# A change to a kernel

A Trainium2 kernel in Tile for eight cores. Each change is traced through the code before it is run; then its result is given, and at the end why.

## The inputs

From the reference program:

~~~python
kernel_name = 'mk_adaln_ffn_d1_seqx_r4_bf0c65'
~~~

The reference program's inputs, by name, type and shape, before any split over the cores:

~~~text
x: bfloat16 [32, 64, 1024]
cond_128: bfloat16 [32, 128]
fside_S_0: bfloat16 [64]
L0_cond_weight: bfloat16 [64, 16, 9]
L0_cond_c_weight: bfloat16 [64, 128]
L0_ffn_A_w: bfloat16 [512, 1024]
L0_ffn_B_w: bfloat16 [1024, 512]
L0_ffn_Wq_w: bfloat16 [16, 1024]
L0_ffn_keys: bfloat16 [64, 16]
~~~

## The kernel

This version passes the check below.

~~~python
import concourse.bass as bass
import concourse.tile as tile
from concourse import mybir
from concourse.libnrt import PhysicalAddress, logical_to_physical_core_id
from concourse.kernels.custom_comms.operand import get_peer_info
from concourse.masks import make_identity
BF = mybir.dt.bfloat16
F16 = mybir.dt.float16
F32 = mybir.dt.float32
I32 = mybir.dt.int32
ALU = mybir.AluOpType
ACTF = mybir.ActivationFunctionType
ET = mybir.EngineType
R = 8
NB = 4
L = 1024
HS = 2.0 ** -6
MS = 2.0 ** 8
XW = L + 8
NP = 4
N_WARM = 5
def input_shard_spec():
    ranks = ("core_a", "core_b", "hbm")
    return {"x": (ranks, None, None), "cond_128": (ranks, None), "L0_ffn_B_w": (ranks, None)}
def kernel(tc, ins, outs):
    nc = tc.nc
    x, cond, bias = ins["x"], ins["cond_128"], ins["fside_S_0"]
    cw, ccw = ins["L0_cond_weight"], ins["L0_cond_c_weight"]
    A, B = ins["L0_ffn_A_w"], ins["L0_ffn_B_w"]
    Wq, keys = ins["L0_ffn_Wq_w"], ins["L0_ffn_keys"]
    out = outs[0]
    with (
        tc.sbuf_pool(name="consts", bufs=1) as cp,
        tc.sbuf_pool(name="work", bufs=2) as wp,
        tc.psum_pool(name="ps", bufs=1) as pp,
        tc.manual_schedule(engines={ET.PE, ET.SP, ET.Activation, ET.DVE}),
    ):
        xc = [cp.tile([128, 2, XW], BF, name=f"xc{i}") for i in range(2)]
        w_sb = cp.tile([64, 144], BF, name="w_sb")
        a_d = [cp.tile([128, 4, 256], BF, name=f"a_d{r}") for r in range(2)]
        Ad = A[:, :].rearrange("(a i r) (k f) -> k r i a f", i=32, r=4, k=4)
        a_sb = cp.tile([128, 2, 1024], BF, name="a_sb")
        Av = A[:, :].rearrange("(p rr) d -> p rr d", rr=4)
        nc.sync.dma_start(w_sb[:], cw[:, :, :].rearrange("o c k -> o (c k)"))
        for xt in xc:
            nc.vector.memset(xt[:, :, 0:4], 0.0)
            nc.vector.memset(xt[:, :, L + 3:XW], 0.0)
        ones = cp.tile([128, 128], BF, name="ones")
        nc.vector.memset(ones[:], 1.0)
        dummy = cp.tile([128, 512], BF, name="dummy")
        nc.vector.memset(dummy[:], 0.0)
        tiny = cp.tile([1, 1], F32, name="tiny")
        nc.scalar.activation(tiny[:], ones[0:1, 0:1], ACTF.Exp)
        xv = x[:, :, :].rearrange("n c l -> c n l")
        def load_x(n0, t):
            nc.sync.dma_start(xc[n0 // 2][t:128:2, :, 4 - t:4 - t + L], xv[:, n0:n0 + 2, :])
        b_sb = cp.tile([128, 64], BF, name="b_sb")
        nc.vector.memset(b_sb[:], 0.0)
        cc_sb = cp.tile([68, 128], BF, name="cc_sb")
        keys_sb = cp.tile([64, 16], BF, name="keys_sb")
        wq_sb = cp.tile([16, 1024], BF, name="wq_sb")
        bw_sb = cp.tile([128, 512], BF, name="bw_sb")
        xr = cp.tile([128, 2, 1024], BF, name="xr")
        xrv = x[:, :, :].rearrange("(t n) c l -> (n c) t l", t=2)
        load_x(0, 0)
        load_x(0, 1)
        nc.sync.dma_start(cc_sb[0:64, :], ccw[:, :])
        nc.sync.dma_start(keys_sb[:], keys[:, :])
        nc.sync.dma_start(bw_sb[:], B[:, :])
        nc.sync.dma_start(a_sb[:, 0, :], Av[:, 2, :])
        nc.sync.dma_start(a_sb[:, 1, :], Av[:, 3, :])
        def load_d(r):
            for k in range(4):
                nc.sync.dma_start(a_d[r][32 * k:32 * k + 32], Ad[k, r])
        load_d(0)
        load_d(1)
        load_x(2, 0)
        load_x(2, 1)
        nc.sync.dma_start(xr[:, 0, :], xrv[:, 0, :])
        ident = cp.tile([128, 128], BF, name="ident")
        make_identity(nc, ident[:])
        nc.gpsimd.dma_start(cc_sb[64:68, :], cond[:, :])
        nc.gpsimd.dma_start(b_sb[0:1, :], bias[:].unsqueeze(0))
        nc.gpsimd.dma_start(wq_sb[:], Wq[:, :])
        w4 = cp.tile([64, 10, 16, 2], BF, name="w4")
        nc.vector.memset(w4[:, 0, :, 0], 0.0)
        nc.vector.memset(w4[:, 9, :, 1], 0.0)
        wv = w_sb[:].rearrange("o (c k) -> o k c", k=9)
        nc.vector.tensor_scalar_mul(w4[:, 1:10, :, 0], wv, HS)
        nc.vector.tensor_scalar_mul(w4[:, 0:9, :, 1], wv, HS)
        def warm(k, nm, tag):
            t = pp.tile([128, 512], F32, name=nm, tag=tag)
            for i in range(k):
                nc.tensor.matmul(t[:], lhsT=dummy[:, 0:128], rhs=dummy[:], start=True, stop=True)
        ht = cp.tile([128, 8, NB * 64], F16, name="ht")
        cb = cp.tile([128, 64], F16, name="cb")
        def conv_tiles():
            return [pp.tile([128, 2, 8, 16], F32, name=f"cv{g}", tag=f"C{g}") for g in range(4)]
        def conv(ps, n0, n, first=False):
            for i, s in enumerate([2, 4, 0, 6, -2, 8, -4, 10]):
                q0, q1 = max(0, 2 - s), min(7, 11 - s)
                for g in range(4):
                    r = slice(g * 32, (g + 1) * 32)
                    nc.tensor.matmul(
                        ps[g][:, n, q0:q1 + 1, :].rearrange("m q o -> m (q o)"),
                        lhsT=xc[n0 // 2][r, n, s + 4:s + 5 + 8 * 127:8],
                        rhs=vr[r, s - 2 + q0:s - 1 + q1, :],
                        start=(first and i == 0), stop=False, skip_group_check=True,
                        tile_position=(g * 32, 0),
                    )
        def conv_bias(ps, n0, n, first):
            for g in range(4):
                r = slice(g * 32, (g + 1) * 32)
                k = g * 32 + n0 + n
                nc.tensor.matmul(
                    ps[g][:, n], lhsT=ident[r, k:k + 1].to_broadcast([32, 128]),
                    rhs=cb[r, g * 16:(g + 1) * 16].unsqueeze(1).to_broadcast([32, 8, 16]),
                    start=first, stop=True, skip_group_check=True, tile_position=(g * 32, 0),
                )
        def conv_evac(ps, n0, g, eng):
            dst = ht[:, :, n0 * 64:(n0 + 2) * 64].rearrange("m q (n o) -> m n q o", n=2)
            eng(dst[:, :, :, g * 16:(g + 1) * 16], ps[g][:])
        atp = [cp.tile([128, 8, 128], BF, name=f"atp{r}") for r in range(2)]
        atd = [[cp.tile([128, 128, 2], BF, name=f"atd{r}{u}") for u in range(4)] for r in range(2)]
        bt = cp.tile([128, R, 4, 128], BF, name="bt")
        bm = cp.tile([128, 4, 128], BF, name="bm")
        a32 = [a[:].rearrange("p a f -> p (a f)").bitcast(I32).rearrange(
            "p (b m u) -> p u b m", b=4, u=4) for a in a_d]
        def tr_d(r, u):
            nc.vector.transpose(
                atd[r][u][:].rearrange("m j e -> m (j e)").bitcast(I32), a32[r][:, u])
        bv = bw_sb[:].rearrange("o (j r) -> o r j", r=4)
        av = a_sb[:].rearrange("j r (m p) -> j r p m", p=8)
        def tr_a(r, tag):
            tp = pp.tile([128, 8, 128], BF, name="tp", tag=tag)
            for q in range(8):
                nc.tensor.transpose(tp[:, q, :], av[:, r, 7 - q, :], ident[:])
            return tp
        def ev_a(r, tp, eng):
            eng(atp[r][:], tp[:])
        def tr_b():
            tp = pp.tile([128, 4, 128], BF, name="tpb", tag="T0")
            for r in range(4):
                nc.tensor.transpose(tp[:, r, :], bv[:, r, :], ident[:])
            return tp
        act, dve = nc.scalar.copy, nc.vector.tensor_copy
        zg = cp.tile([128, 4, NB * 64], BF, name="zg")
        y = cp.tile([128, 2, NP, 256], BF, name="y")
        ybuf = cp.tile([128, R - 1, 2, NP, 256], BF, name="ybuf")
        def scores(t):
            tok = slice(t * 128, (t + 1) * 128)
            sc = pp.tile([128, 64], F32, name="sc", tag="G")
            for q in range(8):
                nc.tensor.matmul(sc[:], lhsT=ht[:, q, tok], rhs=mt[:, q, :],
                                 start=(q == 0), stop=(q == 7))
            return sc
        class Router:
            def __init__(self, sc, fill=lambda: None):
                self.sc = sc
                self.m1 = wp.tile([128, 8], F32, name="m1")
                nc.vector.max(self.m1[:], sc[:])
                fill()
                self.nm = wp.tile([128, 1], F32, name="nm")
                self.s1 = wp.tile([128, 64], F32, name="s1")
                nc.vector.tensor_scalar_mul(self.nm[:], self.m1[:, 0:1], -1.0 / (HS * MS))
                nc.vector.match_replace(self.s1[:], self.m1[:], sc[:], -3.0e38)
            def exp(self):
                self.e1 = wp.tile([128, 64], F32, name="e1")
                nc.scalar.activation(self.e1[:], self.sc[:], ACTF.Exp, bias=self.nm[:],
                                     scale=1.0 / (HS * MS))
            def top(self, fill=lambda: None):
                self.m2 = wp.tile([128, 8], F32, name="m2")
                nc.vector.max(self.m2[:], self.s1[:])
                fill()
                self.s2 = wp.tile([128, 64], F32, name="s2")
                nc.vector.match_replace(self.s2[:], self.m2[:], self.s1[:], -3.0e38)
            def gates(self):
                self.g = wp.tile([128, 64, 2], BF, name="g")
                self.gs = wp.tile([128, 1], F32, name="gs")
                nc.vector.scalar_tensor_tensor(
                    out=self.g[:], in0=self.s2[:].unsqueeze(2).to_broadcast([128, 64, 2]),
                    scalar=-3.0e38, in1=self.e1[:].unsqueeze(2).to_broadcast([128, 64, 2]),
                    op0=ALU.is_le, op1=ALU.mult, accum_out=self.gs[:],
                )
            def recip(self):
                self.rs = wp.tile([128, 1], F32, name="rs")
                nc.vector.reciprocal(self.rs[:], self.gs[:])
        def z_tiles(tags):
            return [pp.tile([128, k, 128], F32, name=f"zp{i}", tag=tag)
                    for i, (tag, k) in enumerate(zip(tags, (2, 1, 1)))]
        def ffn_p(t, z, r):
            for q in range(8):
                nc.tensor.matmul(z[0][:, r, :], lhsT=atp[r][:, q, :],
                                 rhs=ht[:, q, t * 128:(t + 1) * 128],
                                 start=(q == 0), stop=(q == 7))
        def ffn_d(t, z, r, us=range(4)):
            for u in us:
                for e in range(2):
                    nc.tensor.matmul(
                        z[1 + r][:, 0, :], lhsT=atd[r][u][:, :, e],
                        rhs=ht[:, 7 - 2 * u - e, t * 128:(t + 1) * 128],
                        start=(u == 0 and e == 0), stop=(u == 3 and e == 1),
                    )
        def expand(r, tag, eng=nc.scalar.mul):
            gp = pp.tile([128, 128], F32, name="gp", tag=tag)
            nc.tensor.matmul(gp[:], lhsT=r.g[:].rearrange("k e r -> k (e r)"), rhs=ident[:],
                             start=True, stop=True)
            r.gs2 = wp.tile([128, 128], F32, name="gs2")
            eng(r.gs2[:], gp[:], 4.0 / HS)
        def gating(t, z, r, i):
            tok = slice(t * 128, (t + 1) * 128)
            r0, k = [(2, 2), (0, 1), (1, 1)][i]
            nc.vector.tensor_tensor(
                out=zg[:, r0:r0 + k, tok], in0=z[i][:],
                in1=r.gs2[:].unsqueeze(1).to_broadcast([128, k, 128]), op=ALU.mult,
            )
        def ffn_out(t, h, tag):
            tok = slice(t * 128, (t + 1) * 128)
            op = pp.tile([128, 256], F32, name="op", tag=tag)
            for nb in (2, 3, 0, 1):
                nc.tensor.matmul(
                    op[:], lhsT=zg[:, nb, tok],
                    rhs=bt[:, 2 * h:2 * h + 2, nb, :],
                    start=(nb == 2), stop=(nb == 1),
                )
            return op
        def y_evac(t, h, op, r):
            nc.vector.scalar_tensor_tensor(
                out=y[:, t, h, :], in0=op[:], scalar=r.rs[:],
                in1=xr[:, t, h * 256:(h + 1) * 256], op0=ALU.mult, op1=ALU.add,
            )
        warm(N_WARM, "warm0", "G")
        vr = cp.tile([128, 10, 16], BF, name="vr")
        vps = pp.tile([128, 10, 16], F32, name="vps", tag="T1")
        for j in range(10):
            for g in range(4):
                nc.tensor.matmul(
                    vps[g * 32:(g + 1) * 32, j, :],
                    lhsT=w4[:, j].rearrange("o c t -> o (c t)"),
                    rhs=ident[0:64, g * 16:(g + 1) * 16], start=True, stop=True,
                    skip_group_check=True, tile_position=(0, g * 32),
                )
        nc.vector.tensor_copy(vr[:], vps[:])
        ctp = pp.tile([128, 128], BF, name="ctp", tag="Z")
        warm(2, "warm1", "G")
        nc.tensor.transpose(ctp[:, 0:68], cc_sb[:], ident[0:68, 0:68])
        ct = cp.tile([128, 64], BF, name="ct")
        cd = cp.tile([128, 4, 32], BF, name="cd")
        nc.vector.memset(cd[:], 0.0)
        nc.vector.tensor_copy(cd[:, :, 0:NB], ctp[:, 64:68].unsqueeze(1).to_broadcast([128, 4, NB]))
        nc.scalar.copy(ct[:], ctp[:, 0:64])
        ktp = pp.tile([128, 128], BF, name="ktp", tag="G")
        nc.tensor.transpose(ktp[0:16, 0:64], keys_sb[:], ident[0:64, 0:64])
        kt = cp.tile([16, 64], BF, name="kt")
        nc.scalar.mul(kt[:], ktp[0:16, 0:64], MS)
        cv = conv_tiles()
        conv(cv, 0, 0, True)
        cbp = pp.tile([128, 64], F32, name="cbp", tag="Z")
        nc.tensor.matmul(cbp[:], lhsT=cd[:].rearrange("k g n -> k (g n)"), rhs=ct[:],
                         start=True, stop=False)
        nc.tensor.matmul(cbp[:], lhsT=ones[:], rhs=b_sb[:], start=False, stop=True)
        nc.scalar.mul(cb[:], cbp[:], HS)
        b_tp = tr_b()
        nc.scalar.copy(bm[:], b_tp[:])
        with tc.collective(replica_groups=[list(range(R))], shared_outs=[bt[:]], sems=1,
                           stream="weights") as bc:
            (recv,) = bc.sems
            inc = bc.remote_dma_broadcast_einops(
                bt[:].rearrange("j r q o -> j r (q o)"), bm[:].rearrange("j q o -> j (q o)"),
                remote_sem=recv, repeat="R p f -> S p R f")
            bc.wait_inc(recv, inc, acquire=[bt[:]])
        conv(cv, 0, 1)
        for n in range(2):
            conv_bias(cv, 0, n, False)
        conv_evac(cv, 0, 0, act)
        for g in range(1, 4):
            conv_evac(cv, 0, g, dve)
        mtp = pp.tile([128, 8, 64], F32, name="mtp", tag="G")
        wqv = wq_sb[:].rearrange("r (m p) -> r p m", p=8)
        for q in range(8):
            nc.tensor.matmul(mtp[:, q, :], lhsT=wqv[:, 7 - q, :], rhs=kt[:], start=True, stop=True)
        mt = cp.tile([128, 8, 64], F16, name="mt")
        nc.scalar.copy(mt[:], mtp[:])
        a0 = tr_a(0, "T0")
        a1 = tr_a(1, "T1")
        ev_a(0, a0, act)
        ev_a(1, a1, act)
        sc = scores(0)
        for u in range(3):
            tr_d(0, u)
        z = z_tiles(["Z", "C1", "G"])
        ffn_d(0, z, 0, (0, 1, 2))
        r0 = Router(sc, lambda: tr_d(0, 3))
        r0.exp()
        r0.top(lambda: tr_d(1, 0))
        tr_d(1, 1)
        r0.gates()
        tr_d(1, 2)
        tr_d(1, 3)
        r0.recip()
        ffn_p(0, z, 0)
        ffn_d(0, z, 0, (3,))
        ffn_p(0, z, 1)
        expand(r0, "C0")
        ffn_d(0, z, 1)
        for i in range(3):
            gating(0, z, r0, i)
        op = ffn_out(0, 0, "T0")
        y_evac(0, 0, op, r0)
        nc.vector.memset(xr[0:1, 1, 0:1], 0.0)
        nc.sync.dma_start(xr[:, 1, :], xrv[:, 1, :])
        op = ffn_out(0, 1, "T1")
        y_evac(0, 1, op, r0)
        cv = conv_tiles()
        for n in range(2):
            conv_bias(cv, 2, n, n == 0)
            conv(cv, 2, n)
        conv_evac(cv, 2, 0, act)
        conv_evac(cv, 2, 2, dve)
        conv_evac(cv, 2, 1, act)
        conv_evac(cv, 2, 3, dve)
        op = ffn_out(0, 2, "T0")
        y_evac(0, 2, op, r0)
        op = ffn_out(0, 3, "T1")
        r1 = Router(scores(1))
        y_evac(0, 3, op, r0)
        r1.exp()
        r1.top()
        r1.gates()
        r1.recip()
        z = z_tiles(["C0", "C1", "C2"])
        ffn_p(1, z, 0)
        ffn_p(1, z, 1)
        ffn_d(1, z, 0)
        expand(r1, "C3")
        ffn_d(1, z, 1)
        for i in range(3):
            gating(1, z, r1, i)
        for h in range(NP):
            op = ffn_out(1, h, ["Z", "T0", "T1", "G"][h])
            y_evac(1, h, op, r1)
        with tc.collective(
            replica_groups=[list(range(R))], shared_outs=[ybuf[:]], sems=4 * NP
        ) as cc:
            ov = out[:, :, :].rearrange(
                "(r t n) c (h l) -> t h (n c) r l", r=R, t=2, h=NP)
            for arm in tc.SwitchCoreId([ET.Pool, ET.SP], n=128):
                rank = arm.logical % R
                base = arm.logical - rank
                pas = [
                    PhysicalAddress.from_phys(
                        logical_to_physical_core_id(base + r, arm.node_id_4, trn_type="TRN2"),
                        node_id=arm.node_id_4)
                    for r in range(R)
                ]
                peers = [get_peer_info(pas[r], pas[0]) for r in range(R)]
                near = [r for r in range(1, R) if peers[r].peer_dma_mask == 0xFFFF]
                far = [r for r in range(1, R) if peers[r].peer_dma_mask != 0xFFFF]
                pieces = [(t, h) for t in range(2) for h in range(NP)]
                if rank:
                    peer = peers[rank]
                    for i, (t, h) in enumerate(pieces):
                        cc.remote_dma(
                            ybuf[:, rank - 1, t, h, :], y[:, t, h, :],
                            remote_sem=cc.sems[2 * i + (rank in far)],
                            pid=peer.peer_pid, routing_id=peer.peer_routing_id,
                            dma_engine_mask=peer.peer_dma_mask,
                        )
                else:
                    cc.wait_entry_barrier(synchronizes=[ybuf[:]])
                    def own(i):
                        t, h = pieces[i]
                        k = 2
                        nc.sync.dma_start(ov[t, h:h + k, :, 0, :].rearrange("h p l -> p h l"),
                                          y[:, t, h:h + k, :])
                    def theirs(i, k, grp):
                        t, h = pieces[i]
                        total = sum(bin(peers[r].peer_dma_mask).count("1") for r in grp)
                        cc.wait_inc(cc.sems[2 * i + k], total,
                                    acquire=[ybuf[:, r - 1, t, h, :] for r in grp])
                        lo = 0
                        for j in range(1, len(grp) + 1):
                            if j == len(grp) or grp[j] != grp[j - 1] + 1:
                                a, b = grp[lo], grp[j - 1] + 1
                                nc.sync.dma_start(ov[t, h, :, a:b, :], ybuf[:, a - 1:b - 1, t, h, :])
                                lo = j
                    for step in ("o0 o2 n0 f0 n1 f1 n2 f2 n3 f3 o4 n4 f4 n5 f5 "
                                 "n6 f6 o6 n7 f7").split():
                        i = int(step[1])
                        if step[0] == "o":
                            own(i)
                        elif step[0] == "n":
                            theirs(i, 0, near)
                        else:
                            theirs(i, 1, far)
~~~

## The check

Each version is built for the chip and then run in the instruction-level simulator with its race detector on. The run must end, and the outputs must be finite and agree with the reference within bounds. A version can fail by a data race, a semaphore race, a deadlock, NaN or inf, wrong values, a read of memory that it has not written, or a refusal by the build. The simulator fills memory that was never written with NaN and refuses most reads of bytes that still belong to an earlier tile. Tile gives a tile its slot at its first write; tiles of one tag take their slots in the order in which the code first writes them, while other ready work may be reordered; a deadlock over slots is found when the kernel is built.

## Change 1, to the kernel above

~~~diff
--- before.py
+++ after.py
@@ -21,7 +21,7 @@
 N_WARM = 5
 def input_shard_spec():
     ranks = ("core_a", "core_b", "hbm")
-    return {"x": (ranks, None, None), "cond_128": (ranks, None), "L0_ffn_B_w": (ranks, None)}
+    return {"x": (ranks, None, None), "cond_128": (ranks, None)}
 def kernel(tc, ins, outs):
     nc = tc.nc
     x, cond, bias = ins["x"], ins["cond_128"], ins["fside_S_0"]
@@ -66,22 +66,25 @@
         load_x(0, 1)
         nc.sync.dma_start(cc_sb[0:64, :], ccw[:, :])
         nc.sync.dma_start(keys_sb[:], keys[:, :])
-        nc.sync.dma_start(bw_sb[:], B[:, :])
         nc.sync.dma_start(a_sb[:, 0, :], Av[:, 2, :])
-        nc.sync.dma_start(a_sb[:, 1, :], Av[:, 3, :])
-        def load_d(r):
-            for k in range(4):
-                nc.sync.dma_start(a_d[r][32 * k:32 * k + 32], Ad[k, r])
-        load_d(0)
-        load_d(1)
+        for k in range(8):
+            if k == 2:
+                nc.sync.dma_start(a_sb[:, 1, :], Av[:, 3, :])
+            nc.sync.dma_start(a_d[k // 4][32 * (k % 4):32 * (k % 4) + 32], Ad[k % 4, k // 4])
+        nc.sync.dma_start(xr[:, 0, 0:512], xrv[:, 0, 0:512])
         load_x(2, 0)
         load_x(2, 1)
-        nc.sync.dma_start(xr[:, 0, :], xrv[:, 0, :])
+        nc.sync.dma_start(xr[:, 0, 512:], xrv[:, 0, 512:])
         ident = cp.tile([128, 128], BF, name="ident")
         make_identity(nc, ident[:])
         nc.gpsimd.dma_start(cc_sb[64:68, :], cond[:, :])
         nc.gpsimd.dma_start(b_sb[0:1, :], bias[:].unsqueeze(0))
         nc.gpsimd.dma_start(wq_sb[:], Wq[:, :])
+        pid = nc.gpsimd.partition_id()
+        nc.gpsimd.dma_start(
+            bw_sb[:].rearrange("(h i) n -> h i n", h=NP),
+            B[:, :].rearrange("(h r i) n -> h r i n", r=R, i=32)[:, bass.ds(pid, 1), :, :]
+            .rearrange("h r i n -> h (r i) n"))
         w4 = cp.tile([64, 10, 16, 2], BF, name="w4")
         nc.vector.memset(w4[:, 0, :, 0], 0.0)
         nc.vector.memset(w4[:, 9, :, 1], 0.0)
@@ -122,8 +125,8 @@
             eng(dst[:, :, :, g * 16:(g + 1) * 16], ps[g][:])
         atp = [cp.tile([128, 8, 128], BF, name=f"atp{r}") for r in range(2)]
         atd = [[cp.tile([128, 128, 2], BF, name=f"atd{r}{u}") for u in range(4)] for r in range(2)]
-        bt = cp.tile([128, R, 4, 128], BF, name="bt")
-        bm = cp.tile([128, 4, 128], BF, name="bm")
+        bt = [cp.tile([128, R, 4, 2, 32], BF, name=f"bt{t}") for t in range(2)]
+        bm = [cp.tile([128, 4, 64], BF, name=f"bm{t}") for t in range(2)]
         a32 = [a[:].rearrange("p a f -> p (a f)").bitcast(I32).rearrange(
             "p (b m u) -> p u b m", b=4, u=4) for a in a_d]
         def tr_d(r, u):
@@ -220,7 +223,7 @@
             for nb in (2, 3, 0, 1):
                 nc.tensor.matmul(
                     op[:], lhsT=zg[:, nb, tok],
-                    rhs=bt[:, 2 * h:2 * h + 2, nb, :],
+                    rhs=bt[h // 2][:, :, nb, h % 2, :],
                     start=(nb == 2), stop=(nb == 1),
                 )
             return op
@@ -260,15 +263,6 @@
                          start=True, stop=False)
         nc.tensor.matmul(cbp[:], lhsT=ones[:], rhs=b_sb[:], start=False, stop=True)
         nc.scalar.mul(cb[:], cbp[:], HS)
-        b_tp = tr_b()
-        nc.scalar.copy(bm[:], b_tp[:])
-        with tc.collective(replica_groups=[list(range(R))], shared_outs=[bt[:]], sems=1,
-                           stream="weights") as bc:
-            (recv,) = bc.sems
-            inc = bc.remote_dma_broadcast_einops(
-                bt[:].rearrange("j r q o -> j r (q o)"), bm[:].rearrange("j q o -> j (q o)"),
-                remote_sem=recv, repeat="R p f -> S p R f")
-            bc.wait_inc(recv, inc, acquire=[bt[:]])
         conv(cv, 0, 1)
         for n in range(2):
             conv_bias(cv, 0, n, False)
@@ -281,7 +275,19 @@
             nc.tensor.matmul(mtp[:, q, :], lhsT=wqv[:, 7 - q, :], rhs=kt[:], start=True, stop=True)
         mt = cp.tile([128, 8, 64], F16, name="mt")
         nc.scalar.copy(mt[:], mtp[:])
-        a0 = tr_a(0, "T0")
+        b_tp = tr_b()
+        def share_b(t):
+            nc.scalar.copy(bm[t][:], b_tp[:, :, 64 * t:64 * t + 64])
+            with tc.collective(replica_groups=[list(range(R))], shared_outs=[bt[t][:]], sems=1,
+                               stream=f"weights{t}") as bc:
+                (recv,) = bc.sems
+                inc = bc.remote_dma_broadcast_einops(
+                    bt[t][:].rearrange("j r q h i -> j r (q h i)"),
+                    bm[t][:].rearrange("j q o -> j (q o)"),
+                    remote_sem=recv, repeat="R p f -> S p R f")
+                bc.wait_inc(recv, inc, acquire=[bt[t][:]])
+        share_b(0)
+        a0 = tr_a(0, "Z")
         a1 = tr_a(1, "T1")
         ev_a(0, a0, act)
         ev_a(1, a1, act)
@@ -298,6 +304,7 @@
         tr_d(1, 2)
         tr_d(1, 3)
         r0.recip()
+        share_b(1)
         ffn_p(0, z, 0)
         ffn_d(0, z, 0, (3,))
         ffn_p(0, z, 1)
~~~

### Trace

1. The diff, hunk by hunk.
 - Shard spec: `L0_ffn_B_w` drops out, so each core holds all of B.
 - Loads: the old `bw_sb` load goes; `a_sb`/`a_d` loads are interleaved in one loop; `xr[:, 0, :]` is loaded in halves 0:512 and 512:.
 - Pool: `partition_id()`, then a DMA into `bw_sb` from B indexed with `bass.ds(pid, 1)`.
 - `bt`, `bm`: each becomes a list of two tiles, `[128,8,4,2,32]` and `[128,4,64]`.
 - `ffn_out`: the rhs becomes `bt[h // 2][:, :, nb, h % 2, :]`.
 - The broadcast block before `conv(cv, 0, 1)` is removed.
 - `tr_b()` (tag T0) now follows `mt`; `share_b(0)` follows it; `a0` moves from T0 to Z.
 - `share_b(1)` is placed after `r0.recip()`.

2. SP loads. The loop at k=0 loads `a_d[0][0:32]` from `Ad[0,0]`; k=2 first loads `a_sb[:,1]`, then `a_d[0][64:96]` from `Ad[2,0]`; k=4 gives `a_d[1][0:32]` from `Ad[0,1]`; k=7 gives `a_d[1][96:128]` from `Ad[3,1]`. These are the eight pairs of the old `load_d`, each once. The `xr` halves cover columns 0 to 1023, and `y_evac(0, h)` reads 256h to 256h+255, so every read has a writer under the same name. Tile waits on each DMA separately, so the new order carries no hidden data dependency.

3. Which rows of B does core p now hold? The old shard was 128 rows of 512 on eight cores, so B has 1024 rows. `(h r i)` with h=4, r=8, i=32 is 4*8*32 = 1024. After `ds(pid,1)` the source is [4,1,32,512]; `h (r i) n` gives [4,32,512], with h stepping 256 rows. Partition 32h+i receives row 256h+32p+i. For p=0, partition 32 holds row 256; for p=7, partition 127 holds row 1023, the last, so the index stays in bounds for pid 0 to 7.

4. Is the destination `bw_sb[:].rearrange("(h i) n -> h i n", h=NP)` legal for a DMA? Its dims are [32 rows,4], [1 row,32], [1,512]: the second dim steps whole partitions. The Trainium skill, on DMA, warns that an SBUF-side pattern whose non-leading dim steps whole partitions builds and runs but mis-addresses, because the partition comes from dim 0 alone. Its example is `(k p) f -> p k f`, where the partition dims are in another order.
 Here the order is kept: 32 trips of one row followed by the next h are exactly 128 consecutive rows, so the same pattern is [row,128],[1,512], with partition in dim 0. The same skill page lets source and destination be judged by their own dims when engines are chosen. Whether the builder folds the two dims is not in the printed lines. Read flat, the bytes are right; unfolded on the chip they would go wrong. The point stays open as the main risk.

5. Pool details. `pid` is read on `nc.gpsimd` and used by a `nc.gpsimd` DMA, so the register belongs to its engine. Both sides are BF, so there is no cast. The load stands after `make_identity` and three small loads, none of which waits on PE. That pid equals the slot number in the broadcast is checked next.

6. Layout through the transpose. `tr_b` gives `tpb[j, r, o]` with o = 32h+i. `share_b(0)` copies o 0:64 (h=0,1), `share_b(1)` copies 64:128 (h=2,3): [128,4,64] into [128,4,64]. The broadcast source is 4*64 = 256 elements; the destination `j r (q h i)` is 8 x 256, with 256 = 4*2*32. So `bt[t][j, R, q, h%2, i]` holds output row 256h+32R+i.
 For h=0, rhs `bt[0][:, :, nb, 0, :]` is [128,8,32], 256 columns in the order 32R+i. For h=3, `bt[1][..., 1, :]` gives rows 768+32R+i. The old rhs `2h:2h+2` gave rows 256h to 256h+255 in the same order. Slot R comes from core R as before, and the output arms use `arm.logical % R`; with pid the same rank, the columns agree. How `partition_id` is numbered is not printed.

7. Removed block. Its `wait_inc` acquired `bt[:]` before `ffn_out`. Each new block has its own `recv`, increment total and `acquire=[bt[t][:]]`. `ffn_out(0,0)` reads `bt[0]` and `ffn_out(0,2)` reads `bt[1]`; both shares stand earlier in the code. The remote data in `bt` has only the acquire to order it against PE reads. The stream names differ and the semaphores are separate, so one arrival cannot satisfy the other's wait.

8. Could T0 deadlock? The T0 order is b_tp, then op of `ffn_out(0,0)`. b_tp is released after the second ACT copy. ACT order: mt, bm[0], `ev_a(0)`, `ev_a(1)`, `r0.exp`, bm[1], the `expand` mul. The exp needs `sc` and `nm`; PE wrote `sc` before these and DVE computes `nm` from it. None needs T0's next tile. PE reaches `ffn_out` only after `expand`, so the copy can finish.

9. Could Z deadlock or overlap? The Z order is ctp, cbp, a0, z[0], then op of `ffn_out(1,0)`. ctp is read by DVE and ACT early; cbp by `nc.scalar.mul(cb[:]...)`, before a0's first transpose in code; a0 by `ev_a(0)`. `ffn_p(0,z,0)` writes z[0] after that. a0 is 8*128*2 = 2048 bytes, one bank. Tags C0–C3, G, T0, T1, Z still make 8 banks. T1 runs vps, a1, op.

10. PSUM bank conflicts: b_tp sits in T0 alone, written by PE and later read by ACT twice; the next T0 writer follows its release. Its transposes are 128 even columns, so the two-slot writes stay aligned.

11. Peers: every core issues both shares at the same program point, and no step before a share depends on a peer's later share. `ffn_out(0,0)` on one core waits for eight sends of half 0, and none of these depends on `ffn_out`. No cycle appears.

12. SBUF: two `bt` tiles of 4096 bytes replace one of 8192; two `bm` of 512 replace one of 1024. There is no growth.

13. Weighing: mapping, tags, waits and shapes all close. The riskiest new access is the split-partition `bw_sb` destination with its runtime source; what favours it is that `(h i)` in order is one uniform run of 128 partitions, with 128 rows delivered to 128 rows. A refusal or misplaced rows there would be the first fault. The forecast is a pass, with that reservation.

Verdict before the run: it passes the check (chance of passing: 66 in 100).

### Result

The version read memory that it had not written, or went out of bounds.

~~~text
concourse.bass_interp.WorkerFailure: Worker process crashed during simulation: 1 (exit code 1), 2 (exit code 1), 3 (exit code 1), 4 (exit code 1), 5 (exit code 1), 6 (exit code 1), 7 (exit code 1), 8 (exit code 1)
Worker 1 raised ValueError: bw_sb_127: access pattern [[16384, 4], [1, 16384]] at element offset 0, with 2-byte elements, spans bytes [0, 32768) of each partition, counted from the tensor's first byte there, but the tensor's bytes there are [0, 1024). On trn2 a run past the end does not wrap into the next partition: it lands on whatever is allocated after the tensor in the same one. Keep the access inside the tensor, or allocate one tensor that covers the whole range
(The other workers' errors are in this exception's `raised`, and on stderr.)
~~~

## Trying a fix

Step 4 named this access. The message's `[16384, 4]` is 32 rows of 512, the `h` step of `(h i) n -> h i n`; `[1, 16384]` is `i` and `n` run together, 32768 bytes against the 1024 of a `bw_sb` row. Each `h` gets its own DMA, partitions in dim 0.

~~~diff
--- before.py
+++ after.py
@@ -82,8 +82,9 @@
         nc.gpsimd.dma_start(wq_sb[:], Wq[:, :])
         pid = nc.gpsimd.partition_id()
-        nc.gpsimd.dma_start(
-            bw_sb[:].rearrange("(h i) n -> h i n", h=NP),
-            B[:, :].rearrange("(h r i) n -> h r i n", r=R, i=32)[:, bass.ds(pid, 1), :, :]
-            .rearrange("h r i n -> h (r i) n"))
+        for h in range(NP):
+            nc.gpsimd.dma_start(
+                bw_sb[32 * h:32 * h + 32, :],
+                B[256 * h:256 * h + 256, :].rearrange("(r i) n -> r i n", i=32)[bass.ds(pid, 1), :, :]
+                .rearrange("r i n -> (r i) n"))
         w4 = cp.tile([64, 10, 16, 2], BF, name="w4")
         nc.vector.memset(w4[:, 0, :, 0], 0.0)
~~~

Each of four DMAs now writes `bw_sb[32 * h:32 * h + 32, :]`, 512 elements in each of 32 partitions, from rows 256h+32p to 256h+32p+31. All 128 partitions are written once, with no new tile. What remains is whether the runtime slice folds to [32, 512], whether `partition_id` matches the broadcast slot, and whether the two streams, not yet shown to pass, hide another fault. The first two look sound, so a pass is likely. Chance of passing: 83 in 100.

The patched version passed the check.

The run confirms that four DMAs, each with its partitions in dim 0, clear the message and give correct values, so `partition_id` matches the broadcast slot in the simulator; the patched version was not run on a chip. The patch cures the fault and keeps the whole change. It gives up the single DMA into `bw_sb`: Pool now issues four.

## Why change 1 failed

The deciding rule is the one that step 4 quotes from the Trainium skill's page on DMA: the partition comes from dim 0 alone, and a later dim steps inside the same partition's row. The order in which the dims stand does not lift it. Before the change `bw_sb[:]` was written whole, with its 128 partitions in dim 0. In the message `h` stays apart in dim 0, while `i` and `n`, which are contiguous, are run together. By that page a chip would also be harmed: dim 0 reaches only partitions 0, 32, 64 and 96, bytes land in whatever follows `bw_sb` there, and its other 124 partitions stay unwritten.

The trace in hindsight. Step 4 went wrong. It quoted the exact line and the right warning, then set it aside because "the order is kept" and 32 rows then the next `h` "are exactly 128 consecutive rows". It stated that the pattern is the same as `[row,128],[1,512]`, which holds only if `h` and `i` are joined; it did note that whether the builder folds them is not printed, and left that open. The warning covers a non-leading dim that steps whole partitions, apart from a destination walked through a DGE shape register, which nothing printed shows here; the dim order in its example is no exemption. The view has shape [4, 32, 512], whose second dim steps one row.

The sentence that the skill "lets source and destination be judged by their own dims when engines are chosen" is beside the point: the page looks at each pattern's slowest dim and takes an engine count that divides both, which says nothing of partition addressing. Step 13 called the line the riskiest and still let "one uniform run of 128 partitions" outweigh it. The row arithmetic in steps 3 and 6 recounts correctly as a flat reading, and the patched version, which delivers those same rows to those same partitions, passed.

To carry over. When a change splits the partition dim of an SBUF tile in a DMA destination, check that dim 0 alone steps the partitions as the DMA carries them, and do not count on the split dims being joined again.
